# A change to a kernel

A Trainium2 kernel in raw Bass for eight cores. Each change is traced through the code before it is run; then its result is given, and at the end why.

## The inputs

The reference program's inputs, by name, type and shape, before any split over the cores:

~~~text
x: float32 [32, 256, 256]
ctx_1024: float32 [32, 256, 256]
itok_BxS2_4_31999: int32 [32, 256]
ctxb_2048x64: float32 [32, 256, 64]
L0_xattn_A: float32 [64, 64]
L0_xattn_Bmat: float32 [256, 64]
L0_xattn_Cmat: float32 [64, 256]
L0_xattn_W_in: float32 [256, 256]
L0_xattn_b_in: float32 [256]
L0_xattn_W_qkv: float32 [768, 256]
L0_xattn_b_qkv: float32 [768]
L0_xattn_W_o: float32 [256, 256]
L0_xattn_b_o: float32 [256]
L0_xattn_W_prog: float32 [256, 64]
L0_xattn_b_prog: float32 [256]
L0_xattn_g1: float32 [256]
L0_xattn_beta1: float32 [256]
L0_xattn_g2: float32 [256]
L0_xattn_beta2: float32 [256]
~~~

## The kernel

This version passes the check below. Parts that the changes do not touch are left out, as marked.

~~~python
from contextlib import ExitStack
import concourse.bass as bass
from concourse import mybir
F32 = mybir.dt.float32
F32R = mybir.dt.float32r
ALU = mybir.AluOpType
ACT = mybir.ActivationFunctionType
AX = mybir.AxisListType
P = 128
EPS = 1e-5
CORES = 8
def xattn_seq_kernel(nc, x, ctx_in, probs, wkvT, wqT, vectors, pack, rows, wprog, out):
    B, T, H = x.shape
    PR = probs.shape[2]
    S = PR
    HD = 32
    NH = H // HD
    NG = H // P
    NJ = P // HD
    NC = T // P
    SCALE = float(HD) ** -0.5
    TO = P // B
    NK = T // TO
    HV = HD + 1
    NS = 3
    assert TO == 32 and 2 * S == P and pack.shape[1] == 2 * NG * H + NG * S + H + S
    stack = ExitStack()
    with stack:
        def sb(name, shape, dt=F32):
            return stack.enter_context(nc.sbuf_tensor(name, shape, dt))
        def sem(name):
            return stack.enter_context(nc.semaphore(name))
        def sems(name, n):
            return [sem(f"{name}{i}") for i in range(n)]
        ident = sb("ident", [P, P])
# ... lines 36 to 38 left out
        sel_batch = sb("sel_batch", [P, B])
# ... lines 40 to 43 left out
        packed = sb("packed", [P, 2 * NG * H + NG * S + H + S])
# ... lines 45 to 47 left out
        prob_part = sb("prob_part", [P, PR])
        prob_meanT = sb("prob_meanT", [PR, B, TO])
        wu_raw = sb("wu_raw", [P, NG, S])
        wu = sb("wu", [P, NG, S])
# ... lines 52 to 54 left out
        win_nat = packed[:, NG * H:2 * NG * H].rearrange("p (m h) -> p m h", m=NG)
        bmat = packed[:, 2 * NG * H:2 * NG * H + NG * S].rearrange("p (m s) -> p m s", m=NG)
        c2 = packed[:, 2 * NG * H + NG * S:2 * NG * H + NG * S + H]
        aT2 = packed[:, 2 * NG * H + NG * S + H:]
        g1, beta1, bq, bk, bv, g2, beta2, b_in = [vecs[:, i] for i in range(8)]
# ... lines 60 to 69 left out
        neg_max = sb("neg_max", [P, NG, NC, P])
        neg_maxT = [sb(f"neg_maxT{i}", [P, NG, T], F32R) for i in range(2)]
# ... lines 72 to 79 left out
        oT_first = sb("oT_first", [P, NG, P])
# ... lines 81 to 87 left out
        out_sb = sb("out_sb", [P, 2, H])
        yu = sb("yu", [P, NK, B, TO])
        unit = [stack.enter_context(nc.psum_tensor(f"unit{i}", [P, 4, T], F32)) for i in range(NS)]
        bank = [stack.enter_context(nc.psum_tensor(f"bank{i}", [P, 2, T], F32)) for i in range(2)]
        flat0 = bank[0][:].rearrange("p a b -> p (a b)")
        values_v = flat0[:, 0:NH * HV].rearrange("p (h d) -> p h d", d=HV)
        u_bank = bank[1][S:P, 1, 0:P]
        turn_bank = bank[1][:, 0, :].rearrange("p (g t) -> p g t", g=NG)
        y_bank = [bank[1][:, 1, :]] + [unit[2][:, 2, :]] * (NK - 1)
        z_bank = unit[0][0:S, 0, 0:B]
        out_bank = [unit[1][:, 2 * i, :] for i in range(2)]
        late_mod = unit[2][:, 3, :]
        late_bu = unit[2][S:P, 2, 0:1]
        clock_bank = unit[2][P - HD:P, 0:2].rearrange("p a b -> p (a b)")
        consts_pool = sem("consts_pool")
        consts_dve = sem("consts_dve")
        ones_done = sem("ones_done")
        v_ones = sem("v_ones")
        c_loaded = sems("c_loaded", B)
# ... lines 107 to 114 left out
        pack_in = sem("pack_in")
# ... lines 116 to 132 left out
        turned_psum = sem("turned_psum")
        setup_psum = sem("setup_psum")
        probs_summed = sem("probs_summed")
        sel_zero = sem("sel_zero")
        cT_done = sem("cT_done")
        xT_done = sem("xT_done")
        k_done = sem("k_done")
        q_done = sem("q_done")
        v_done = sem("v_done")
        turned_done = sem("turned_done")
        setup_done = sem("setup_done")
        score_psum = sems("score_psum", 2)
        max_done = sem("max_done")
        logit_psum = sems("logit_psum", 2)
        exp_done = sem("exp_done")
        first_psum = sem("first_psum")
        first_max_done = sem("first_max_done")
        first_bias_done = sem("first_bias_done")
# ... lines 151 to 156 left out
        oT_psum = sem("oT_psum")
        oT_done = sem("oT_done")
# ... lines 159 to 178 left out
        z_ready = sem("z_ready")
        y_ready = sem("y_ready")
        def wait(eng, s, value):
            if value > 0:
                eng.wait_ge(s, value)
        pairs = [("scores", 0, 0), ("scores", 0, 1), ("logits", 0, 0), ("scores", 1, 0), ("logits", 0, 1), ("scores", 1, 1),
                 ("logits", 1, 0), ("scores", 2, 0), ("logits", 1, 1), ("scores", 2, 1), ("logits", 2, 0), ("logits", 2, 1),
                 ("scores", 3, 0), ("scores", 3, 1), ("logits", 3, 0), ("logits", 3, 1)]
        def unit_number(what, s, g, u):
            return 2 * pairs.index((what, s, g)) + u
        def unit_of(what, s, g, u):
            return unit[unit_number(what, s, g, u) % NS]
        singles = [("context", 0), ("keys", 0), ("x", 0), ("queries", 0), ("context", 1), ("values", 0), ("keys", 1), ("x", 1),
                   ("turned", 0), ("queries", 1), ("context", 2), ("values", 1), ("turned", 1), ("x", 2), ("keys", 2),
                   ("context", 3), ("queries", 2), ("turned", 2), ("values", 2), ("x", 3), ("keys", 3), ("turned", 3),
                   ("queries", 3), ("first", 3), ("turned", 4), ("values", 3), ("turned", 5),
                   ("first values", 0), ("firstT", 3), ("turned", 6), ("setup", 0), ("turned", 7)]
        def bank_number(what, n):
            i = singles.index((what, n))
            if i < singles.index(("queries", 3)):
                return i % 2
            return 1 if what in ("first", "firstT", "setup") or (what, n) == ("turned", 5) else 0
        def bank_of(what, n):
            return bank[bank_number(what, n)]
        def bank_before(what, n):
            i = singles.index((what, n))
            same = [one for one in singles[:i] if bank_number(*one) == bank_number(what, n)]
            return same[-1] if same else None
        def single_read(what, n):
            return {"context": (cT_done, n + 1), "x": (xT_done, n + 1), "keys": (k_done, n + 1), "queries": (q_done, n + 1),
                    "values": (v_done, n + 1), "turned": (turned_done, n + 1), "setup": (setup_done, n + 1),
                    "first": (first_exp, 1), "firstT": (firstT_done, 1),
                    "first values": (o_done, 1)}[what]
        last_parts = [(slice(0, H // 2), out_bank[(NK - 1) % 2][:, 0:H // 2]), (slice(H // 2, H), turn_bank[:, 0])]
        block = stack.enter_context(nc.Block())
        @block.sync
        def _(sp):
            def load_c(b):
                sp.dma_start(c_in[:, b], ctx_in[b].rearrange("(c p) h -> p c h", p=P)).then_inc(c_loaded[b], 16)
            def load_x(b):
                sp.dma_start(x_in[:, b], x[b].rearrange("(c p) h -> p c h", p=P)).then_inc(x_loaded[b], 16)
            sp.dma_start(c_in[:, 0, 0], ctx_in[0, 0:P]).then_inc(c_first[0], 16)
            load_x(0)
            sp.dma_start(wkv[:, :, 0:H], wkvT[:, :, 0:H]).then_inc(wk_in, 16)
            sp.dma_start(wq[:], wqT).then_inc(wq_in, 16)
            load_c(1)
            sp.dma_start(wkv[:, :, H:2 * H], wkvT[:, :, H:2 * H]).then_inc(wv_in, 16)
            load_x(1)
            for b in range(2, B):
                load_c(b)
                load_x(b)
            sp.dma_start(packed[:], pack).then_inc(pack_in, 16)
            sp.dma_start(prob_in[:], probs.rearrange("b (k t) s -> (b k) t s", k=TO)).then_inc(progs_in, 16)
            sp.dma_start(wprogT[:], wprog).then_inc(progs_in, 16)
            sp.dma_start(row_in[:], rows.unsqueeze(0).broadcast_to([P, 2, H])).then_inc(rows_in, 16)
            for b in range(B):
                sp.dma_start(resid[TO * b:TO * b + TO], x[b].rearrange("(k t) h -> t k h", t=TO)).then_inc(resid_in, 16)
            for k in range(NK):
                sp.wait_ge(out_done, k + 1 + (k == NK - 1))
                sp.dma_start(out[:, TO * k:TO * k + TO], out_sb[:, k % 2]).then_inc(stored[k % 2], 16)
            for n in range(2):
                sp.wait_ge(stored[n], 16 * (NK // 2))
        @block.gpsimd
        def _(pool):
            pool.memset(ident[:], 0.0).then_inc(consts_pool, 1)
            pool.wait_ge(consts_pool, 1)
            pool.affine_select(out=ident[:], in_=ident[:], compare_op=ALU.not_equal, fill=1.0, base=0,
                               pattern=[[-1, P]], channel_multiplier=1).then_inc(consts_pool, 1)
            pool.memset(neg_max[:], 0.0).then_inc(consts_pool, 1)
            pool.wait_ge(consts_dve, 1)
            def deviations(b, first, moments, done):
                pool.wait_ge(moments, 1)
                pool.tensor_tensor(rstd1[:, b, first:first + 2], rstd1[:, b, first:first + 2], minus_half[:], ALU.pow)\
                    .then_inc(done, 1)
            def normalise(src, b, first, rstd, done):
                pool.wait_ge(rstd, 1)
                for c in range(NC):
                    m = first + c
                    last = pool.tensor_scalar(src[:, b, c], src[:, b, c], mv1[:, b, m, 0:1], rstd1[:, b, m:m + 1],
                                              ALU.subtract, ALU.mult)
                last.then_inc(done, 1)
            for b in range(B):
                deviations(b, 2, c_moments[b], c_rstd[b])
                if b == 0:
                    deviations(b, 0, x_moments[b], x_rstd[b])
                if b:
                    if b > 1:
                        normalise(c_in, b, 2, c_rstd[b], c_normed[b])
                    deviations(b, 0, x_moments[b], x_rstd[b])
                    normalise(x_in, b, 0, x_rstd[b], x_normed[b])
            pool.wait_ge(progs_in, 16 * 2)
            pool.tensor_tensor(prob_in[:, 0:4], prob_in[:, 0:4], prob_in[:, 4:8], ALU.add).then_inc(probs_summed, 1)
            pool.wait_ge(probs_summed, 1)
            pool.tensor_tensor(prob_in[:, 0:2], prob_in[:, 0:2], prob_in[:, 2:4], ALU.add).then_inc(probs_summed, 1)
            pool.wait_ge(probs_summed, 2)
            pool.tensor_tensor(prob_part[:], prob_in[:, 0], prob_in[:, 1], ALU.add).then_inc(probs_summed, 1)
            pool.wait_ge(rows_in, 16)
            pool.wait_ge(resid_in, 16 * B)
            pool.tensor_tensor(resid[:], resid[:], row_in[:, 0].unsqueeze(1).broadcast_to([P, NK, H]), ALU.add)\
                .then_inc(resid_pre, 1)
            for k in range(NK):
                pool.wait_ge(stats2_done, k + 1)
                pool.tensor_tensor(rstd2[:], rstd2[:], minus_half[:, 0:1], ALU.pow).then_inc(pool_pow2, 1)
                pool.wait_ge(norm2_done, k + 1)
                if k == 0:
                    pool.wait_ge(setup_done, 3)
                pool.tensor_tensor(resid[:, k], resid[:, k], mod[:], ALU.add).then_inc(base_done, 1)
        @block.scalar
        def _(act):
            act.dma_start(c_in[:, 0, 1], ctx_in[0, P:T]).then_inc(c_first[1], 16)
            act.dma_start(vecs[:], vectors).then_inc(vecs_in, 16)
            act.wait_ge(consts_dve, 2)
            act.activation(table_seed[:, 0:1], table_seed[:, 1:2], ACT.Exp)
            def context(b):
                act.wait_ge(vecs_in, 16)
                act.wait_ge(cT_psum, b + 1)
                for k in range(NG if b else 1):
                    last = act.activation(cnT[b % 2][:, k], bank_of("context", b)[:, k], ACT.Identity,
                                          scale=g1[:, k:k + 1], bias=beta1[:, k:k + 1])
                last.then_inc(cT_done, 1)
            def states(b):
                act.wait_ge(xT_psum, b + 1)
                for k in range(NG if b else 1):
                    last = act.activation(xnT[b % 2][:, k], bank_of("x", b)[:, k], ACT.Identity,
                                          scale=g1[:, k:k + 1], bias=beta1[:, k:k + 1])
                last.then_inc(xT_done, 1)
            def keys(b):
                act.wait_ge(k_psum, b + 1)
                for g in range(NG):
                    last = act.activation(kT[b][:, g], bank_of("keys", b)[:, g], ACT.Identity, bias=bk[:, g:g + 1])
                last.then_inc(k_done, 1)
            def queries(b):
                act.wait_ge(q_psum, b + 1)
                for g in range(NG):
                    last = act.activation(qT[b][:, g], bank_of("queries", b)[:, g], ACT.Identity, bias=bq[:, g:g + 1])
                last.then_inc(q_done, 1)
            def keep_values(b):
                act.wait_ge(v_psum, b + 1)
                act.wait_ge(v_ones, 1)
                for c in range(NC):
                    last = act.activation(v_aug[:, b, c, :, 0:HD],
                                          bank_of("values", b)[:, c].rearrange("p (h d) -> p h d", d=HD), ACT.Identity)
                last.then_inc(v_done, 1)
            def exponentials(s, g, u):
                act.wait_ge(logit_psum[u], 2 * (2 * s + g) + 2)
                act.activation(probs_exp[s][:, NJ * g + 2 * u:NJ * g + 2 * u + 2].rearrange("p j c t -> p (j c) t"),
                               unit_of("logits", s, g, u)[:], ACT.Exp, scale=SCALE).then_inc(exp_done, 1)
            def keep_maxima(s, g):
                act.wait_ge(turned_psum, 2 * s + g + 1)
                act.activation(neg_maxT[s % 2][:, g], bank_of("turned", 2 * s + g)[:, 0], ACT.Identity).then_inc(turned_done, 1)
            def turn_first():
                act.wait_ge(oT_psum, 1)
                for g in range(NG):
                    last = act.activation(oT_first[:, g], turn_bank[:, g], ACT.Identity, bias=bv[:, g:g + 1])
                last.then_inc(oT_done, 1)
            def first_exponentials():
                act.wait_ge(first_bias_done, 1)
                for g in range(NG):
                    last = act.activation(first_rows[:, g], bank_of("first", B - 1)[:, g], ACT.Exp,
                                          scale=SCALE, bias=first_bias[:, g:g + 1])
                last.then_inc(first_exp, 1)
            def keep_first():
                act.wait_ge(firstT_psum, 1)
                act.activation(first_probs[:].rearrange("p g c t -> p (g c) t"),
                               bank_of("firstT", B - 1)[:].rearrange("p a (c t) -> p (a c) t", t=P), ACT.Identity)\
                    .then_inc(firstT_done, 1)
            context(0)
# ... lines 346 to 368 left out
            exponentials(1, 1, 0)
            exponentials(1, 1, 1)
            first_exponentials()
            keep_values(3)
            exponentials(2, 0, 0)
            exponentials(2, 0, 1)
            keep_first()
            exponentials(2, 1, 0)
            exponentials(2, 1, 1)
            turn_first()
            keep_maxima(3, 0)
            for g in range(NG):
                for u in range(2):
                    exponentials(3, g, u)
            for t in range(1, T):
                act.wait_ge(z_ready, t)
                act.activation(yu[0:S, t // TO, :, t % TO], z_bank, ACT.Silu).then_inc(y_ready, 1)
        @block.vector
        def _(dve):
            dve.memset(minus_half[:], -0.5).then_inc(consts_dve, 1)
            dve.memset(table_seed[:], 0.0).then_inc(consts_dve, 1)
            dve.memset(ones[:], 1.0).then_inc(consts_dve, 1)
            dve.memset(sel_batch[:], 0.0).then_inc(sel_zero, 1)
            dve.wait_ge(sel_zero, 1)
            for b in range(B):
                dve.memset(sel_batch[TO * b:TO * b + TO, b:b + 1], 1.0 / T).then_inc(sel_zero, 1)
            dve.memset(v_aug[:, :, :, :, HD:HV], 1.0).then_inc(v_ones, 1)
            dve.memset(yu[0:S, 0, :, 0:1], 0.0).then_inc(y_ready, 1)
            dve.wait_ge(consts_dve, 3)
            dve.tensor_copy(ones_r[:], ones[:]).then_inc(ones_done, 1)
            def statistics(src, b, first, loaded, stat, moments):
                for c in range(NC):
                    dve.wait_ge(loaded[c % len(loaded)], 16)
                    ins = dve.bn_stats(stat1[:, b, first + c], src[:, b, c])
                ins.then_inc(stat, 1)
                dve.wait_ge(stat, 1)
                for c in range(NC):
                    ins = dve.bn_aggr(mv1[:, b, first + c], stat1[:, b, first + c])
                ins.then_inc(stat, 1)
                dve.wait_ge(stat, 2)
                dve.tensor_scalar(rstd1[:, b, first:first + 2], mv1[:, b, first:first + 2, 1], EPS, None, ALU.add)\
                    .then_inc(moments, 1)
            def context_statistics(b):
                statistics(c_in, b, 2, [c_loaded[b]] if b else c_first, c_stat[b], c_moments[b])
            def state_statistics(b):
                statistics(x_in, b, 0, [x_loaded[b]], x_stat[b], x_moments[b])
            def maximum(s, g, u):
                dve.wait_ge(score_psum[u], 2 * (2 * s + g) + 2)
                dve.wait_ge(consts_pool, 3)
                dve.tensor_reduce(neg_max[:, g, :, 2 * HD * u:2 * HD * u + 2 * HD:HD].rearrange("p c j -> p j c"),
                                  unit_of("scores", s, g, u)[:].rearrange("p (j c) t -> p j c t", c=NC),
                                  AX.X, ALU.max, negate=True).then_inc(max_done, 1)
            def keep_maxima(s, g):
                dve.wait_ge(turned_psum, 2 * s + g + 1)
                dve.tensor_copy(neg_maxT[s % 2][:, g], bank_of("turned", 2 * s + g)[:, 0]).then_inc(turned_done, 1)
            def normalise(src, b, first, rstd, done):
                dve.wait_ge(rstd, 1)
                for c in range(NC):
                    m = first + c
                    dve.tensor_scalar(src[:, b, c], src[:, b, c], mv1[:, b, m, 0:1], rstd1[:, b, m:m + 1],
                                      ALU.subtract, ALU.mult).then_inc(done, 1)
            context_statistics(0)
            state_statistics(0)
# ... lines 432 to 444 left out
            for g in range(NG):
                last = dve.tensor_scalar(qT[0][:, g], bank_of("queries", 0)[:, g], bq[:, g:g + 1], None, ALU.add)
            last.then_inc(q_done, 1)
            context_statistics(2)
            def divide_first():
                dve.wait_ge(o_psum, 2)
                dve.reciprocal(rinv[:], values_v[:, :, HD]).then_inc(dve_rinv, 1)
                dve.wait_ge(dve_rinv, 1)
                dve.tensor_tensor(o_sb[:], values_v[:, :, 0:HD], rinv[:].unsqueeze(2).broadcast_to([P, NH, HD]),
                                  ALU.mult).then_inc(o_done, 1)
            def divide(k):
                dve.wait_ge(later_psum, B * k)
                dve.reciprocal(rinv[:], values_v[:, :, HD]).then_inc(later_rinv, 1)
                dve.wait_ge(later_rinv, k)
                dve.tensor_tensor(o_sb[:], values_v[:, :, 0:HD], rinv[:].unsqueeze(2).broadcast_to([P, NH, HD]),
                                  ALU.mult).then_inc(later_o_done, 1)
            def keep_turned(k):
                dve.wait_ge(laterT_psum, NJ * k)
                dve.tensor_tensor(oT[:], turn_bank, bv.unsqueeze(2).broadcast_to([P, NG, P]), ALU.add).then_inc(laterT_done, 1)
            def setup_input():
                dve.wait_ge(setup_psum, 1)
                nat = bank_of("setup", 0)[:, 0, 0:NG * S].rearrange("p (k s) -> p k s", k=NG)
                for k in range(NG):
                    dve.tensor_scalar(wu[:, k], nat[:, k], g2[:, k:k + 1], None, ALU.mult)
                dve.tensor_copy(wu_raw[:], nat)
                dve.tensor_copy(prob_meanT[:], bank_of("setup", 0)[0:PR, 1, 0:B].unsqueeze(2).broadcast_to([PR, B, TO]))\
                    .then_inc(setup_done, 1)
            def setup_shift():
                dve.wait_ge(setup_psum, 2)
                dve.tensor_copy(bu[S:P, :], late_bu).then_inc(setup_done, 1)
            def setup_rows():
                dve.wait_ge(rows_in, 16)
                dve.tensor_tensor(mod[:], late_mod, row_in[:, 1], ALU.add).then_inc(setup_done, 1)
            def first_maximum():
                dve.wait_ge(first_psum, NJ)
                dve.tensor_reduce(first_max[:], bank_of("first", B - 1)[:], AX.X, ALU.max, negate=True)\
                    .then_inc(first_max_done, 1)
                dve.wait_ge(first_max_done, 1)
                dve.tensor_scalar(first_bias[:], first_max[:], SCALE, None, ALU.mult).then_inc(first_bias_done, 1)
            maximum(0, 0, 0)
            maximum(0, 0, 1)
# ... lines 486 to 493 left out
            maximum(1, 0, 1)
            keep_maxima(1, 0)
            maximum(1, 1, 0)
            maximum(1, 1, 1)
            keep_maxima(1, 1)
            maximum(2, 0, 0)
            maximum(2, 0, 1)
            first_maximum()
            keep_maxima(2, 0)
            maximum(2, 1, 0)
            maximum(2, 1, 1)
            keep_maxima(2, 1)
            setup_input()
            maximum(3, 0, 0)
            divide_first()
            maximum(3, 0, 1)
            maximum(3, 1, 0)
            maximum(3, 1, 1)
            def make_rows(k):
                dve.wait_ge(y_psum, B * (k + 1))
                dve.wait_ge(resid_pre, 1)
                dve.tensor_tensor(resid[:, k], y_bank[k], resid[:, k], ALU.add).then_inc(x1_done, 1)
                dve.wait_ge(x1_done, k + 1)
                dve.bn_stats(stat2[:], resid[:, k]).then_inc(dve_stat2, 1)
                dve.wait_ge(dve_stat2, k + 1)
                dve.bn_aggr(mv2[:], stat2[:]).then_inc(dve_mv2, 1)
                dve.wait_ge(dve_mv2, k + 1)
                dve.tensor_scalar(nmean2[:], mv2[:, 0:1], -1.0, None, ALU.mult)
                dve.tensor_scalar(rstd2[:], mv2[:, 1:2], EPS, None, ALU.add).then_inc(stats2_done, 1)
                if k == 0:
                    keep_maxima(B - 1, 1)
                dve.wait_ge(pool_pow2, k + 1)
                dve.tensor_scalar(xn2[:], resid[:, k], nmean2[:], rstd2[:], ALU.add, ALU.mult).then_inc(norm2_done, 1)
            def make_input(k):
                if k == 0:
                    setup_shift()
                dve.wait_ge(x2T_psum, NJ * (k + 1))
                dve.tensor_copy(xn2T[:], turn_bank).then_inc(x2T_done, 1)
                dve.wait_ge(u_psum, 2 * (k + 1))
                dve.tensor_scalar(yu[S:P, k].rearrange("p b t -> p (b t)"), u_bank, bu[S:P, :], None, ALU.add)\
                    .then_inc(u_done, 1)
            def output(k):
                dve.wait_ge(out_psum, B * (k + 1))
                dve.wait_ge(base_done, k + 1)
                wait(dve, stored[k % 2], 16 * (k // 2))
                dve.tensor_tensor(out_sb[:, k % 2], out_bank[k % 2], resid[:, k], ALU.add).then_inc(out_done, 1)
            make_rows(0)
            make_input(0)
            setup_rows()
            divide(1)
            for k in range(1, NK):
# ... lines 545 to 555 left out
            for n, (cols, src) in enumerate(last_parts):
                dve.wait_ge(out_psum, B * (NK - 1) + n + 1)
                dve.tensor_tensor(out_sb[:, k % 2, cols], src, resid[:, k, cols], ALU.add).then_inc(out_done, 1)
        @block.tensor
        def _(pe):
            def raise_clock(n):
                for _ in range(n):
                    pe.matmul(bank[0][:, 0, 0:P], ident[:], ident[:], start=True, stop=True)
            def take_bank(what, n):
                if bank_before(what, n):
                    pe.wait_ge(*single_read(*bank_before(what, n)))
                return bank_of(what, n)
            def take_units(what, s, g):
                for u in range(2):
                    i = unit_number(what, s, g, u)
                    if i >= NS:
                        before, s1, g1_ = pairs[(i - NS) // 2]
                        pe.wait_ge(max_done if before == "scores" else exp_done, 4 * s1 + 2 * g1_ + (i - NS) % 2 + 1)
            def transposes(src, b, halves, normed, by_block):
                for c in range(NC):
                    pe.wait_ge(normed, c + 1 if by_block else 1)
                    for k in range(NG):
                        last = pe.transpose(halves[k][:, P * c:P * c + P], src[:, b, c, P * k:P * k + P], ident[:])
                return last
            def context_transposed(b):
                dst = take_bank("context", b)
                halves = [dst[:, 0], unit[0][:, 0] if b == 0 else dst[:, 1]]
                transposes(c_in, b, halves, c_normed[b], b < 2).then_inc(cT_psum, 1)
            def x_transposed(b):
                dst = take_bank("x", b)
                halves = [dst[:, 0], unit[1][:, 0] if b == 0 else dst[:, 1]]
                transposes(x_in, b, halves, x_normed[b], b < 1).then_inc(xT_psum, 1)
            def keys(b):
                pe.wait_ge(wk_in, 16)
                pe.wait_ge(cT_done, b + 1)
                if b == 0:
                    pe.wait_ge(c_second_half, 1)
                dst = take_bank("keys", b)
                for g in range(NG):
                    for k in range(NG):
                        last = pe.matmul(dst[:, g], wkv[:, k, P * g:P * g + P], cnT[b % 2][:, k],
                                         start=(k == 0), stop=(k == NG - 1))
                last.then_inc(k_psum, 1)
            def queries(b):
                pe.wait_ge(wq_in, 16)
                pe.wait_ge(xT_done, b + 1)
                if b == 0:
                    pe.wait_ge(x_second_half, 1)
                dst = take_bank("queries", b)
                for g in range(NG):
                    for k in range(NG):
                        last = pe.matmul(dst[:, g], wq[:, k, P * g:P * g + P], xnT[b % 2][:, k],
                                         start=(k == 0), stop=(k == NG - 1))
                last.then_inc(q_psum, 1)
            def project_values(b):
                pe.wait_ge(wv_in, 16)
                dst = take_bank("values", b)
                for c in range(NC):
                    for k in range(NG):
                        last = pe.matmul(dst[:, c], cnT[b % 2][:, k, P * c:P * c + P], wkv[:, k, H:2 * H],
                                         start=(k == 0), stop=(k == NG - 1))
                last.then_inc(v_psum, 1)
            def head_rows(j):
                return slice(HD * j, HD * j + HD)
            def scores(s, g):
                pe.wait_ge(k_done, s + 1)
                pe.wait_ge(q_done, s + 1)
                take_units("scores", s, g)
                for c in range(NC):
                    for j in range(NJ):
                        prod = pe.matmul(unit_of("scores", s, g, j // 2)[:, 2 * (j % 2) + c],
                                         qT[s][head_rows(j), g, P * c:P * c + P], kT[s][head_rows(j), g],
                                         start=True, stop=True, tile_position=(HD * j, 0))
                        if c == NC - 1:
                            prod.then_inc(score_psum[j // 2], 1)
            def maxima(s, g):
                pe.wait_ge(max_done, 4 * s + 2 * g + 2)
                dst = take_bank("turned", 2 * s + g)
                for c in range(NC):
                    last = pe.transpose(dst[:, 0, P * c:P * c + P], neg_max[:, g, c], ident[:])
                last.then_inc(turned_psum, 1)
            def logits(s, g):
                pe.wait_ge(turned_done, 2 * s + g + 1)
                pe.wait_ge(ones_done, 1)
                take_units("logits", s, g)
                for c in range(NC):
                    for j in range(NJ):
                        pe.matmul(unit_of("logits", s, g, j // 2)[:, 2 * (j % 2) + c],
                                  kT[s][head_rows(j), g, P * c:P * c + P], qT[s][head_rows(j), g],
                                  start=True, stop=False, tile_position=(HD * j, 0))
                    for j in range(NJ):
                        prod = pe.matmul(unit_of("logits", s, g, j // 2)[:, 2 * (j % 2) + c],
                                         ones_r[head_rows(j)], neg_maxT[s % 2][head_rows(j), g],
                                         start=False, stop=True, tile_position=(HD * j, 0))
                        if c == NC - 1:
                            prod.then_inc(logit_psum[j // 2], 1)
            def setup_input():
                dst = take_bank("setup", 0)
                pe.wait_ge(pack_in, 16)
                for k in range(NG):
                    for m in range(NG):
                        pe.matmul(dst[:, 0, S * k:S * k + S], win_nat[:, m, P * k:P * k + P], bmat[:, m],
                                  start=(m == 0), stop=(m == NG - 1))
                pe.wait_ge(probs_summed, 3)
                pe.wait_ge(sel_zero, 1 + B)
                pe.matmul(dst[0:PR, 1, 0:B], prob_part[:], sel_batch[:], start=True, stop=True).then_inc(setup_psum, 1)
            def setup_last():
                pe.wait_ge(setup_done, 1)
                pe.wait_ge(exp_done, 4 * (B - 1) + 2)
                for k in range(NG):
                    pe.matmul(late_bu, wu_raw[:, k], beta2[:, k:k + 1], start=(k == 0), stop=False)
                for m in range(NG):
                    pe.matmul(late_bu, bmat[:, m], b_in[:, m:m + 1], start=False, stop=(m == NG - 1))
                pe.matmul(late_mod, prob_meanT[:].rearrange("p b t -> p (b t)"), wprogT[:], start=True, stop=True)\
                    .then_inc(setup_psum, 1)
            def first_scores():
                e = B - 1
                pe.wait_ge(k_done, e + 1)
                pe.wait_ge(q_done, e + 1)
                dst = take_bank("first", e)
                for g in range(NG):
                    for j in range(NJ):
                        prod = pe.matmul(dst[head_rows(j), g], qT[e][head_rows(j), g, 0:TO], kT[e][head_rows(j), g],
                                         start=True, stop=True, tile_position=(HD * j, HD * j))
                        if g == NG - 1:
                            prod.then_inc(first_psum, 1)
            def first_transposed():
                pe.wait_ge(first_exp, 1)
                dst = take_bank("firstT", B - 1)
                for g in range(NG):
                    for c in range(NC):
                        last = pe.transpose(dst[:, g, P * c:P * c + P], first_rows[:, g, P * c:P * c + P], ident[:])
                last.then_inc(firstT_psum, 1)
            def values_first(first):
                for h in range(NH):
                    g, j = divmod(h, NJ)
                    for c in range(NC):
                        for b in (first, first + 1):
                            if b == B - 1:
                                weights = first_probs[:, g, c, TO * j:TO * j + TO]
                            else:
                                weights = probs_exp[b][:, h, c, 0:TO]
                            last = pe.matmul(values_v[TO * b:TO * b + TO, h], weights, v_aug[:, b, c, h],
                                             start=(c == 0), stop=(c == NC - 1), tile_position=(0, TO * b))
                last.then_inc(o_psum, 1)
            def values(k, b, h, c):
                prod = pe.matmul(values_v[TO * b:TO * b + TO, h], probs_exp[b][:, h, c, TO * k:TO * k + TO],
                                 v_aug[:, b, c, h], start=(c == 0), stop=(c == NC - 1), tile_position=(0, TO * b))
                if h == NH - 1 and c == NC - 1:
                    prod.then_inc(later_psum, 1)
            def two_batches(k, first, heads):
                for h in heads:
                    for c in range(NC):
                        for b in (first, first + 1):
                            values(k, b, h, c)
            def half_head(k, n):
                if n == 0:
                    pe.wait_ge(later_o_done, k - 1)
                for b in range(B):
                    values(k, b, n // NC, n % NC)
            def out_transposed():
                pe.wait_ge(o_done, 1)
                for g in range(NG):
                    last = pe.transpose(turn_bank[:, g], o_sb[:].rearrange("p h d -> p (h d)")[:, P * g:P * g + P],
                                        ident[:])
                last.then_inc(oT_psum, 1)
            def first_project(part):
                cols, g = slice(H // 2 * (part // 2), H // 2 * (part // 2) + H // 2), part % 2
                if part == 0:
                    pe.wait_ge(oT_done, 1)
                prod = pe.matmul(y_bank[0][:, cols], oT_first[:, g], woT[:, g, cols], start=(g == 0), stop=(g == NG - 1))
                if part == 3:
                    prod.then_inc(y_psum, B)
            def first_norm_transposed():
                pe.wait_ge(norm2_done, 1)
                for g in range(NG):
                    last = pe.transpose(turn_bank[:, g], xn2[:, P * g:P * g + P], ident[:])
                last.then_inc(x2T_psum, NJ)
            def scan_input(k, g):
                if g == 0:
                    pe.wait_ge(x2T_done, k + 1)
                for i in range(2):
                    prod = pe.matmul(u_bank[HD * i:HD * i + HD], wu[:, g, HD * i:HD * i + HD], xn2T[:, g],
                                     start=(g == 0), stop=(g == NG - 1), tile_position=(0, S + HD * i))
                    if g == NG - 1:
                        prod.then_inc(u_psum, 1)
            def keep_clock_tiled(columns):
                pe.matmul(clock_bank[:, 0:columns], aT2[:, 0:HD], woT[:, 0, 0:columns], start=True, stop=True,
                          tile_position=(0, P - HD))
            def turned(src, g, done):
                for i in range(NJ):
                    at = P * g + HD * i
                    prod = pe.matmul(turn_bank[HD * i:HD * i + HD, g], src[:, at:at + HD], ident[:],
                                     start=True, stop=True, tile_position=(0, HD * i))
                    if g == NG - 1:
                        prod.then_inc(done, 1)
            def o_turned(k, g):
                if g == 0:
                    pe.wait_ge(later_o_done, k)
                    pe.wait_ge(u_done, k)
                turned(o_sb[:].rearrange("p h d -> p (h d)"), g, laterT_psum)
            def norm_turned(k, g):
                if g == 0:
                    pe.wait_ge(norm2_done, k + 1)
                turned(xn2[:], g, x2T_psum)
            def project(k, part):
                n, g = divmod(part, 2)
                if part == 0:
                    pe.wait_ge(laterT_done, k)
                cols = slice(H // 2 * n, H // 2 * n + H // 2)
                for b in range(B):
                    prod = pe.matmul(y_bank[k][TO * b:TO * b + TO, cols], oT[:, g, TO * b:TO * b + TO], woT[:, g, cols],
                                     start=(g == 0), stop=(g == NG - 1), tile_position=(0, TO * b))
                    if part == 3:
                        prod.then_inc(y_psum, 1)
            def output(k, n):
                if n == 0:
                    wait(pe, out_done, k - 1)
                cols = slice(H // 2 * n, H // 2 * n + H // 2)
                for b in range(B):
                    prod = pe.matmul(out_bank[k % 2][TO * b:TO * b + TO, cols], yu[:, k, b], c2[:, cols],
                                     start=True, stop=True, tile_position=(0, TO * b))
                    if n == 1:
                        prod.then_inc(out_psum, 1)
# ... lines 780 to 808 left out
            keys(3)
            maxima(1, 1)
            scores(2, 0)
            queries(3)
            logits(1, 1)
            first_scores()
            maxima(2, 0)
            scores(2, 1)
            project_values(3)
            logits(2, 0)
            maxima(2, 1)
            take_bank("first values", 0)
            pe.wait_ge(exp_done, 8)
            pe.wait_ge(v_done, B)
            values_first(0)
            first_transposed()
            logits(2, 1)
            setup_input()
            scores(3, 0)
            pe.wait_ge(exp_done, 12)
            pe.wait_ge(firstT_done, 1)
            values_first(2)
            scores(3, 1)
            pe.wait_ge(setup_done, 1)
            out_transposed()
            maxima(3, 0)
            for part in range(4):
                first_project(part)
            logits(3, 0)
            maxima(3, 1)
            logits(3, 1)
            setup_last()
            first_norm_transposed()
            two_batches(1, 0, range(0, 3))
            scan_input(0, 0)
            scan_input(0, 1)
            two_batches(1, 0, range(3, 8))
            pe.wait_ge(exp_done, 4 * B)
            def values_beside(k, parts):
                for n in parts:
                    half_head(k, n)
                keep_clock_tiled(192 if len(parts) < 2 else 160)
            def beside_step_first(at):
                parts = {10: 0, 13: 1, 18: 2, 19: 3, 20: 4, 21: 5, 22: 6, 23: 7, 24: 8, 25: 9, 28: 10, 31: 11}
                if 1 <= at < 9:
                    two_batches(1, 2, [at - 1])
                    keep_clock_tiled(160)
                elif at in (11, 12):
# ... lines 857 to 918 left out
            for t in range(1, T):
                k, at = t // TO + 1, t % TO
                pe.wait_ge(y_ready, t)
                if (t - 1) % TO == 0:
                    pe.wait_ge(u_done, (t - 1) // TO + 1)
                for i in range(2):
                    z = pe.matmul(z_bank[HD * i:HD * i + HD], aT2[:, HD * i:HD * i + HD],
# ... lines 926 to 938 left out
_BATCHED = ["x", "ctx_1024", "ctxb_2048x64"]
def kernel(**inputs):
# ... lines 941 to 946 left out
    H = w["W_o"].shape[0]
    def halves(a):
        return a.reshape(2, 128, a.shape[1]).transpose(1, 0, 2)
    def column(v):
        return v.reshape(2, 128).T
# ... lines 952 to 967 left out
        for core in range(CORES):
# ... lines 969 to 971 left out
        for core in range(CORES):
            maps[core][f"in_{name}"] = a
    for name in _BATCHED + list(shared):
        one = maps[0][f"in_{name}"]
        args.append(nc.dram_tensor(f"in_{name}", one.shape, mb.dt.from_np(one.dtype), kind="ExternalInput").ap())
    out = nc.dram_tensor("out_0", (share,) + given["x"].shape[1:], mb.dt.float32, kind="ExternalOutput").ap()
# ... lines 978 to 981 left out
~~~

## The check

Each version is built for the chip and then run in the instruction-level simulator with its race detector on. The run must end, and the outputs must be finite and agree with the reference within bounds. A version can fail by a data race, a semaphore race, a deadlock, NaN or inf, wrong values, a read of memory that it has not written, or a refusal by the build. The simulator fills memory that was never written with NaN and refuses most reads of bytes that still belong to an earlier tile.

## Change 1, to the kernel above

~~~diff
--- before.py
+++ after.py
@@ -141,6 +141,7 @@
         v_done = sem("v_done")
         turned_done = sem("turned_done")
         setup_done = sem("setup_done")
+        wu_done = sem("wu_done")
         score_psum = sems("score_psum", 2)
         max_done = sem("max_done")
         logit_psum = sems("logit_psum", 2)
@@ -182,8 +183,8 @@
             if value > 0:
                 eng.wait_ge(s, value)
         pairs = [("scores", 0, 0), ("scores", 0, 1), ("logits", 0, 0), ("scores", 1, 0), ("logits", 0, 1), ("scores", 1, 1),
-                 ("logits", 1, 0), ("scores", 2, 0), ("logits", 1, 1), ("scores", 2, 1), ("logits", 2, 0), ("logits", 2, 1),
-                 ("scores", 3, 0), ("scores", 3, 1), ("logits", 3, 0), ("logits", 3, 1)]
+                 ("logits", 1, 0), ("scores", 2, 0), ("logits", 1, 1), ("scores", 2, 1), ("logits", 2, 0), ("scores", 3, 0),
+                 ("logits", 2, 1), ("scores", 3, 1), ("logits", 3, 0), ("logits", 3, 1)]
         def unit_number(what, s, g, u):
             return 2 * pairs.index((what, s, g)) + u
         def unit_of(what, s, g, u):
@@ -192,14 +193,16 @@
                    ("turned", 0), ("queries", 1), ("context", 2), ("values", 1), ("turned", 1), ("x", 2), ("keys", 2),
                    ("context", 3), ("queries", 2), ("turned", 2), ("values", 2), ("x", 3), ("keys", 3), ("turned", 3),
                    ("queries", 3), ("first", 3), ("turned", 4), ("values", 3), ("turned", 5),
-                   ("first values", 0), ("firstT", 3), ("turned", 6), ("setup", 0), ("turned", 7)]
+                   ("first values", 0), ("firstT", 3), ("turned", 6), ("setup", 0)]
         def bank_number(what, n):
             i = singles.index((what, n))
             if i < singles.index(("queries", 3)):
                 return i % 2
-            return 1 if what in ("first", "firstT", "setup") or (what, n) == ("turned", 5) else 0
+            return 1 if what in ("first", "firstT") or (what, n) in (("turned", 5), ("turned", 6)) else 0
         def bank_of(what, n):
             return bank[bank_number(what, n)]
+        def turned_place(n):
+            return unit_of("logits", B - 1, 1, 0)[:, 0] if n == 2 * B - 1 else bank_of("turned", n)[:, 0]
         def bank_before(what, n):
             i = singles.index((what, n))
             same = [one for one in singles[:i] if bank_number(*one) == bank_number(what, n)]
@@ -281,7 +284,7 @@
                 pool.tensor_tensor(rstd2[:], rstd2[:], minus_half[:, 0:1], ALU.pow).then_inc(pool_pow2, 1)
                 pool.wait_ge(norm2_done, k + 1)
                 if k == 0:
-                    pool.wait_ge(setup_done, 3)
+                    pool.wait_ge(setup_done, 4)
                 pool.tensor_tensor(resid[:, k], resid[:, k], mod[:], ALU.add).then_inc(base_done, 1)
         @block.scalar
         def _(act):
@@ -325,12 +328,7 @@
                                unit_of("logits", s, g, u)[:], ACT.Exp, scale=SCALE).then_inc(exp_done, 1)
             def keep_maxima(s, g):
                 act.wait_ge(turned_psum, 2 * s + g + 1)
-                act.activation(neg_maxT[s % 2][:, g], bank_of("turned", 2 * s + g)[:, 0], ACT.Identity).then_inc(turned_done, 1)
-            def turn_first():
-                act.wait_ge(oT_psum, 1)
-                for g in range(NG):
-                    last = act.activation(oT_first[:, g], turn_bank[:, g], ACT.Identity, bias=bv[:, g:g + 1])
-                last.then_inc(oT_done, 1)
+                act.activation(neg_maxT[s % 2][:, g], turned_place(2 * s + g), ACT.Identity).then_inc(turned_done, 1)
             def first_exponentials():
                 act.wait_ge(first_bias_done, 1)
                 for g in range(NG):
@@ -372,10 +370,9 @@
             keep_values(3)
             exponentials(2, 0, 0)
             exponentials(2, 0, 1)
-            keep_first()
             exponentials(2, 1, 0)
             exponentials(2, 1, 1)
-            turn_first()
+            keep_first()
             keep_maxima(3, 0)
             for g in range(NG):
                 for u in range(2):
@@ -420,7 +417,7 @@
                                   AX.X, ALU.max, negate=True).then_inc(max_done, 1)
             def keep_maxima(s, g):
                 dve.wait_ge(turned_psum, 2 * s + g + 1)
-                dve.tensor_copy(neg_maxT[s % 2][:, g], bank_of("turned", 2 * s + g)[:, 0]).then_inc(turned_done, 1)
+                dve.tensor_copy(neg_maxT[s % 2][:, g], turned_place(2 * s + g)).then_inc(turned_done, 1)
             def normalise(src, b, first, rstd, done):
                 dve.wait_ge(rstd, 1)
                 for c in range(NC):
@@ -452,6 +449,9 @@
                 dve.wait_ge(dve_rinv, 1)
                 dve.tensor_tensor(o_sb[:], values_v[:, :, 0:HD], rinv[:].unsqueeze(2).broadcast_to([P, NH, HD]),
                                   ALU.mult).then_inc(o_done, 1)
+            def turn_first():
+                dve.wait_ge(oT_psum, 1)
+                dve.tensor_tensor(oT_first[:], turn_bank, bv.unsqueeze(2).broadcast_to([P, NG, P]), ALU.add).then_inc(oT_done, 1)
             def divide(k):
                 dve.wait_ge(later_psum, B * k)
                 dve.reciprocal(rinv[:], values_v[:, :, HD]).then_inc(later_rinv, 1)
@@ -464,15 +464,17 @@
             def setup_input():
                 dve.wait_ge(setup_psum, 1)
                 nat = bank_of("setup", 0)[:, 0, 0:NG * S].rearrange("p (k s) -> p k s", k=NG)
-                for k in range(NG):
-                    dve.tensor_scalar(wu[:, k], nat[:, k], g2[:, k:k + 1], None, ALU.mult)
-                dve.tensor_copy(wu_raw[:], nat)
+                dve.tensor_copy(wu_raw[:], nat).then_inc(setup_done, 1)
+                dve.tensor_tensor(wu[:], nat, g2.unsqueeze(2).broadcast_to([P, NG, S]), ALU.mult).then_inc(wu_done, 1)
+            def setup_mean():
+                dve.wait_ge(setup_psum, 2)
                 dve.tensor_copy(prob_meanT[:], bank_of("setup", 0)[0:PR, 1, 0:B].unsqueeze(2).broadcast_to([PR, B, TO]))\
                     .then_inc(setup_done, 1)
             def setup_shift():
-                dve.wait_ge(setup_psum, 2)
+                dve.wait_ge(setup_psum, 3)
                 dve.tensor_copy(bu[S:P, :], late_bu).then_inc(setup_done, 1)
             def setup_rows():
+                dve.wait_ge(setup_psum, 4)
                 dve.wait_ge(rows_in, 16)
                 dve.tensor_tensor(mod[:], late_mod, row_in[:, 1], ALU.add).then_inc(setup_done, 1)
             def first_maximum():
@@ -503,12 +505,13 @@
             maximum(2, 1, 0)
             maximum(2, 1, 1)
             keep_maxima(2, 1)
-            setup_input()
             maximum(3, 0, 0)
-            divide_first()
             maximum(3, 0, 1)
             maximum(3, 1, 0)
+            divide_first()
             maximum(3, 1, 1)
+            turn_first()
+            keep_maxima(3, 1)
             def make_rows(k):
                 dve.wait_ge(y_psum, B * (k + 1))
                 dve.wait_ge(resid_pre, 1)
@@ -520,15 +523,16 @@
                 dve.wait_ge(dve_mv2, k + 1)
                 dve.tensor_scalar(nmean2[:], mv2[:, 0:1], -1.0, None, ALU.mult)
                 dve.tensor_scalar(rstd2[:], mv2[:, 1:2], EPS, None, ALU.add).then_inc(stats2_done, 1)
-                if k == 0:
-                    keep_maxima(B - 1, 1)
                 dve.wait_ge(pool_pow2, k + 1)
                 dve.tensor_scalar(xn2[:], resid[:, k], nmean2[:], rstd2[:], ALU.add, ALU.mult).then_inc(norm2_done, 1)
             def make_input(k):
                 if k == 0:
-                    setup_shift()
+                    setup_input()
                 dve.wait_ge(x2T_psum, NJ * (k + 1))
                 dve.tensor_copy(xn2T[:], turn_bank).then_inc(x2T_done, 1)
+                if k == 0:
+                    setup_mean()
+                    setup_shift()
                 dve.wait_ge(u_psum, 2 * (k + 1))
                 dve.tensor_scalar(yu[S:P, k].rearrange("p b t -> p (b t)"), u_bank, bu[S:P, :], None, ALU.add)\
                     .then_inc(u_done, 1)
@@ -630,9 +634,11 @@
                             prod.then_inc(score_psum[j // 2], 1)
             def maxima(s, g):
                 pe.wait_ge(max_done, 4 * s + 2 * g + 2)
-                dst = take_bank("turned", 2 * s + g)
+                if (s, g) != (B - 1, 1):
+                    take_bank("turned", 2 * s + g)
+                dst = turned_place(2 * s + g)
                 for c in range(NC):
-                    last = pe.transpose(dst[:, 0, P * c:P * c + P], neg_max[:, g, c], ident[:])
+                    last = pe.transpose(dst[:, P * c:P * c + P], neg_max[:, g, c], ident[:])
                 last.then_inc(turned_psum, 1)
             def logits(s, g):
                 pe.wait_ge(turned_done, 2 * s + g + 1)
@@ -654,18 +660,22 @@
                 pe.wait_ge(pack_in, 16)
                 for k in range(NG):
                     for m in range(NG):
-                        pe.matmul(dst[:, 0, S * k:S * k + S], win_nat[:, m, P * k:P * k + P], bmat[:, m],
-                                  start=(m == 0), stop=(m == NG - 1))
+                        last = pe.matmul(dst[:, 0, S * k:S * k + S], win_nat[:, m, P * k:P * k + P], bmat[:, m],
+                                         start=(m == 0), stop=(m == NG - 1))
+                last.then_inc(setup_psum, 1)
                 pe.wait_ge(probs_summed, 3)
                 pe.wait_ge(sel_zero, 1 + B)
                 pe.matmul(dst[0:PR, 1, 0:B], prob_part[:], sel_batch[:], start=True, stop=True).then_inc(setup_psum, 1)
-            def setup_last():
+            def setup_shift():
                 pe.wait_ge(setup_done, 1)
                 pe.wait_ge(exp_done, 4 * (B - 1) + 2)
                 for k in range(NG):
                     pe.matmul(late_bu, wu_raw[:, k], beta2[:, k:k + 1], start=(k == 0), stop=False)
                 for m in range(NG):
-                    pe.matmul(late_bu, bmat[:, m], b_in[:, m:m + 1], start=False, stop=(m == NG - 1))
+                    last = pe.matmul(late_bu, bmat[:, m], b_in[:, m:m + 1], start=False, stop=(m == NG - 1))
+                last.then_inc(setup_psum, 1)
+            def setup_rows():
+                pe.wait_ge(setup_done, 3)
                 pe.matmul(late_mod, prob_meanT[:].rearrange("p b t -> p (b t)"), wprogT[:], start=True, stop=True)\
                     .then_inc(setup_psum, 1)
             def first_scores():
@@ -733,6 +743,7 @@
                 last.then_inc(x2T_psum, NJ)
             def scan_input(k, g):
                 if g == 0:
+                    pe.wait_ge(wu_done, 1)
                     pe.wait_ge(x2T_done, k + 1)
                 for i in range(2):
                     prod = pe.matmul(u_bank[HD * i:HD * i + HD], wu[:, g, HD * i:HD * i + HD], xn2T[:, g],
@@ -817,32 +828,33 @@
             project_values(3)
             logits(2, 0)
             maxima(2, 1)
+            scores(3, 0)
             take_bank("first values", 0)
             pe.wait_ge(exp_done, 8)
             pe.wait_ge(v_done, B)
             values_first(0)
+            logits(2, 1)
             first_transposed()
-            logits(2, 1)
-            setup_input()
-            scores(3, 0)
+            scores(3, 1)
+            maxima(3, 0)
             pe.wait_ge(exp_done, 12)
             pe.wait_ge(firstT_done, 1)
             values_first(2)
-            scores(3, 1)
-            pe.wait_ge(setup_done, 1)
+            logits(3, 0)
             out_transposed()
-            maxima(3, 0)
+            maxima(3, 1)
             for part in range(4):
                 first_project(part)
-            logits(3, 0)
-            maxima(3, 1)
             logits(3, 1)
-            setup_last()
+            setup_input()
             first_norm_transposed()
-            two_batches(1, 0, range(0, 3))
+            setup_shift()
             scan_input(0, 0)
             scan_input(0, 1)
-            two_batches(1, 0, range(3, 8))
+            pe.wait_ge(setup_done, 2)
+            two_batches(1, 0, range(0, 2))
+            setup_rows()
+            two_batches(1, 0, range(2, 8))
             pe.wait_ge(exp_done, 4 * B)
             def values_beside(k, parts):
                 for n in parts:
~~~

### Trace

1. Hunks in order, no judgement.
- New semaphore `wu_done`.
- `pairs`: ("scores",3,0) moves before ("logits",2,1), which renumbers PSUM units.
- `singles`: ("turned",7) leaves; setup moves to bank 0 and turned 6 to bank 1. `turned_place(7)` is a slice of a logits unit.
- Pool waits `setup_done` 4 instead of 3.
- ACT: `turn_first` removed, `keep_first` moved later, `keep_maxima` reads `turned_place`.
- DVE: gains `turn_first`. `setup_input` is split into `setup_input` and `setup_mean`, with `wu` now a broadcast multiply. `setup_rows` gains a wait. `divide_first`, `keep_maxima(3, 1)` and `setup_input` move.
- PE: `maxima` handles (3,1) specially, `setup_input` increments twice, `setup_last` is split into `setup_shift` and `setup_rows`, `scan_input` waits `wu_done`, and the tail order changes.

2. Does the new `pairs` order match PE issue order? The new indices are 10 l20, 11 s30, 12 l21, 13 s31, 14 l30, 15 l31. PE issues logits(2,0), scores(3,0), logits(2,1), scores(3,1), logits(3,0), logits(3,1), the same order. Units:
- s30: numbers 22, 23, units 1, 2
- l21: 24, 25, units 0, 1
- s31: 26, 27, units 2, 0
- l30: 28, 29, units 1, 2
- l31: 30, 31, units 0, 1

`take_units` waits:
- s30: `max_done` 12, `exp_done` 9
- l21: `exp_done` 10, `max_done` 13
- s31: `max_done` 14, `exp_done` 11
- l30: `exp_done` 12, `max_done` 15
- l31: `max_done` 16, `exp_done` 13

Each value names the reader of the slot's former contents.

3. Can those waits form a cycle? `max_done` 13 needs `maximum(3, 0, 0)`, which follows `keep_maxima(2, 1)`; maxima(2,1) and scores(3,0) are already issued on PE. `max_done` 15 comes from `maximum(3, 1, 0)`, placed before `divide_first`. `divide_first` needs `o_psum` 2 from `values_first(2)`, which precedes logits(3,0). On ACT, `keep_first` needs `firstT_psum`; `first_transposed` follows logits(2,1), and it waits for `first_exp` 1 and for bank 1's turned 5, `turned_done` 6. No cycle appears in this stretch.

4. Is `turned_place(7)` free? It is `unit[30 % 3][:, 0]`, unit 0. Its former contents are number 27, s31 u=1, read by `maximum(3, 1, 1)`, which is `max_done` 16. `maxima(3, 1)` waits 4*3+2+2 = 16, so the slot is free. logits(3,1) waits `turned_done` 8 before overwriting it. ACT's seventh increment precedes DVE's eighth, because logits(3,0) waits 7 before maxima(3,1) is issued.

5. Banks. The predecessor of turned 6 in bank 1 is firstT (`firstT_done`). `out_transposed` overwrites the same bytes after logits(3,0) waited `turned_done` 7. `first_project` writes `y_bank[0]`, also in bank 1, after `oT_done`, which is DVE's read of `turn_bank`. Setup in bank 0 has "first values" before it, so it waits `o_done` 1. `two_batches` reuses bank 0 after `setup_done` 2, which DVE issues after all three setup reads. These accesses are ordered.

6. New operands. `g2.unsqueeze(2).broadcast_to([P, NG, S])` is an SBUF operand beside `nat` in PSUM. The Trainium skill's PSUM page allows a VectorE instruction at most one PSUM tensor input, and there is one. `turn_first` has the same form with `bv`. `wu` is read by `scan_input` after `wu_done` 1.

7. What waits went with the moved PE blocks? `setup_input` holds `pe.wait_ge(pack_in, 16)`. The old order was `setup_input()`, `scores(3, 0)`, `values_first(2)`, `out_transposed()`, then `first_project`. The new order runs `for part in range(4): first_project(part)`, then `logits(3, 1)`, then `setup_input()`. So `first_project` now comes before that wait.

8. Does `first_project` read bytes covered by `pack_in`? It multiplies `oT_first[:, g]` by `woT[:, g, cols]`. The definition of `woT` is left out. `packed` has 2*NG*H + NG*S + H + S columns: `win_nat` takes NG*H to 2*NG*H, then come `bmat`, `c2` and `aT2`. The first NG*H columns have no printed name, and `woT[:, g, cols]` has exactly NG by H shape. No printed DMA loads a `woT` tensor; the printed SP and ACT lists load wkv, wq, packed, prob_in, wprogT, row_in, resid, inputs and vecs. So `woT` is the head of `packed`, written by `sp.dma_start(packed[:], pack).then_inc(pack_in, 16)`.

9. Does something else order that DMA before `first_project`? Its own wait is `oT_done` 1. Following that back: DVE `turn_first` waits `oT_psum`, PE `out_transposed` waits `o_done`, and DVE `divide_first` waits `o_psum`. PE's earlier printed waits are `exp_done`, `v_done`, `turned_done`, `max_done`, `firstT_done` and the loads of the projections. None is `pack_in`. Pool waits `progs_in`, and its `probs_summed` is waited by PE only inside `setup_input`. Lines 780 to 808 are left out, but the old placement of the wait gave them no need for one. Could a later load's completion stand in? None that SP issues after `packed` is waited for by PE before `first_project`. Nothing printed orders the four matmuls' reads of `woT` after the DMA's write. If the DMA is late, the bytes are unwritten; either way the pair is unordered.

10. Remaining places: the setup split. PE increments `setup_psum` to 1 after the `win_nat` matmuls, then writes `dst[0:PR, 1, 0:B]`. DVE's `setup_input` waits only for 1 and reads `bank[0][:, 0, 0:NG * S]`. `bank[0]` is 2*256*4 = 2 KiB, one PSUM bank, and partitions 0 to 63 are shared. Does `make_rows(0)` order them? From other engines it waits for `y_psum`, `resid_pre` and `pool_pow2`, none after the mean matmul. The Trainium skill's PSUM page counts a TensorE write against a VectorE read in one bank and quadrant as a collision even at disjoint columns. So this pair is unordered too, though timing may keep it apart.

11. `setup_shift` and `setup_rows`. `late_bu` and `late_mod` share the second bank of unit 2. PE `setup_rows` waits `setup_done` 3, which is DVE's read of `late_bu`. `late_bu` itself waits `exp_done` 14, the last reader of l30 u=1 in unit 2. DVE's `setup_rows` waits `setup_psum` 4, and Pool's `setup_done` 4 follows `mod`. No deadlock: DVE runs setup_input, the x2T copy, setup_mean and setup_shift, and PE issues the matching work in a compatible order.

12. Weighing. The slot renumbering, bank moves and semaphore counts hold. Two orders are lost. The moved `setup_input` leaves `first_project` reading `woT` with no `pack_in` wait, met first in program order and unordered on every schedule. The split `setup_psum` then leaves a same-bank read and write unordered. A never-written read would need a late DMA, so it ranks behind. The forecast is a data race report, with the unprinted `woT` line and lines 780 to 808 as the main doubt.

Verdict before the run: it fails with a data race (chance of passing: 7 in 100).

### Result

The version failed with a data race.

~~~text
RaceCondition: Single-core race (core 0)
READ(packed) without proper synchronization with prior op WRITE(packed) that updates pack_in to 16, but this READ only waited on pack_in >= 0. The prior op is SDMA packets on HWDGE queue of SP (qSPDynamicHW) engines 0,1,2,3,4,5,6,7,8,9,10,11,12,13,14,15 (#11 on engine 0).
Prior Instruction I-63 :  SP DMACopy out=[dt.float32@packed_set:[[1472, 128], [1, 1472]]] in=[dt.float32@in_pack_set:[[1472, 128], [1, 1472]]] queue=qSPDynamicHW mode=Copy oob_is_err=True cce_op=AluOpType.bypass single_packet=False ant_dge_precooked=True  update:S[pack_in]+=16
Current Instruction I-1681 :  PE Matmult wait:S[oT_done]>=1 out=[dt.float32@bank1_set+256:[[512, 128], [1, 128]]] in=[dt.float32@packed_set:[[1472, 128], [1, 128]], dt.float32@oT_first_set:[[256, 128], [1, 128]]] start_tensor_calc=True stop_tensor_calc=False tile_size=(128, 128) tile_position=(0, 0) 
~~~

## Trying a fix

Steps 7 to 9 found it: I-1681 is part 0 of `first_project`, its `packed` operand is `woT`, and I-63 updates `pack_in`. A `pack_in` wait of 16 belongs at part 0. Step 10's bank 0 pair is mended too, by making DVE wait for `setup_psum` 2.

~~~diff
--- before.py
+++ after.py
@@ -463,5 +463,5 @@
                 dve.tensor_tensor(oT[:], turn_bank, bv.unsqueeze(2).broadcast_to([P, NG, P]), ALU.add).then_inc(laterT_done, 1)
             def setup_input():
-                dve.wait_ge(setup_psum, 1)
+                dve.wait_ge(setup_psum, 2)
                 nat = bank_of("setup", 0)[:, 0, 0:NG * S].rearrange("p (k s) -> p k s", k=NG)
                 dve.tensor_copy(wu_raw[:], nat).then_inc(setup_done, 1)
@@ -733,4 +733,5 @@
                 cols, g = slice(H // 2 * (part // 2), H // 2 * (part // 2) + H // 2), part % 2
                 if part == 0:
+                    pe.wait_ge(pack_in, 16)
                     pe.wait_ge(oT_done, 1)
                 prod = pe.matmul(y_bank[0][:, cols], oT_first[:, g], woT[:, g, cols], start=(g == 0), stop=(g == NG - 1))
~~~

All 16 increments of the load now precede the first read of `woT`. The mean matmul now precedes DVE's reads of bank 0. Neither wait closes a cycle: the SP load needs no engine, and `probs_summed` 3 comes before Pool's loop, while PE reaches both `setup_psum` increments without waiting for DVE's `setup_input`. The totals are unchanged. A fault hidden by the first, perhaps in left-out lines, is the remaining risk, and it is modest. Chance of passing: 86 in 100.

The patched version failed with a data race.

~~~text
RaceCondition: Single-core race (core 0)
READ(bu) without proper synchronization with prior op WRITE(bu) which is DVE instruction #100, but this READ is only synchronized with DVE instructions through #98.
Prior Instruction I-985 : DVE TensorCopy wait:S[setup_psum]>=3 out=[dt.float32@bu_set+64:[[1, 64], [1, 1]]] in=[dt.float32@unit2_set+66048:[[1024, 64], [1, 1]]]  update:S[setup_done]++1
Current Instruction I-987 : DVE TensorScalarPtr wait:S[u_psum]>=2 out=[dt.float32@yu_set+65536:[[1024, 64], [1, 128]]] in=[dt.float32@bank1_set+33024:[[512, 64], [1, 128]], dt.float32@bu_set+64:[[1, 64], [1, 1]]] op0=AluOpType.add reverse0=False op1=AluOpType.bypass reverse1=False apply_transpose=False is_tensor_scalar_addr=False is_scalar_tensor_tensor=False is_tensor_tensor_scan=False negate_second_output=False  update:S[u_done]++1
~~~

### A second try, on top of the first

The race on `packed` is gone; another that it hid now shows. On DVE, #100 (I-985) is the copy of `late_bu` into `bu` in `setup_shift`, #99 the copy in `setup_mean`, and #98 the copy into `xn2T`. I-987 reads `bu` after `u_psum` 2, which PE gives after `x2T_done` 1. That chain reaches #98 only. Program order on one engine does not make a result visible to a later read. Before the change `setup_shift` stood ahead of the `xn2T` copy, so `x2T_done` covered `bu`; the change put it behind. The repair makes DVE wait for `setup_done` 3, the increment of #100 itself, before I-987. A wait at k = 0 keeps the new order and serves later steps. No other printed result of the moved setup code is read by DVE.

~~~diff
--- before.py
+++ after.py
@@ -534,4 +534,5 @@
                     setup_mean()
                     setup_shift()
+                    dve.wait_ge(setup_done, 3)
                 dve.wait_ge(u_psum, 2 * (k + 1))
                 dve.tensor_scalar(yu[S:P, k].rearrange("p b t -> p (b t)"), u_bank, bu[S:P, :], None, ALU.add)\
~~~

DVE now reads `bu` only after its write has completed. `setup_done` reaches 3 through earlier DVE instructions, and PE gives `setup_psum` 3 in `setup_shift` before it waits for `x2T_done`, so no cycle arises. The fourth increment still comes later, in `setup_rows`, so Pool's wait for 4 keeps its meaning. The remaining risk is a further fault in the reordered tail, where part of the code is left out. Chance of passing: 87 in 100.

The patched version passed the check.

The run confirms the three added or raised waits together; it was not made on a chip. The patch cures both reported races. Its `setup_psum` 2 wait, tested only with the others, gives up part of the split: DVE's `wu_raw` and `wu` work no longer overlaps the mean matmul. That leaves the waits in `setup_mean` and for `pack_in` in `setup_input` redundant. The first try took `woT` as `packed` though its definition is left out.

## Why change 1 failed

The deciding rule: a read of DMA-written bytes must be ordered after the DMA's completion, and the way that the DMA page gives is its full completion increment, by the reader's own wait or through a chain of waits. The passing kernel issued `setup_input()` before `first_project` on PE, so its `pe.wait_ge(pack_in, 16)` stood ahead of the read.

A chip can be harmed as well, because only the semaphore orders the load: a late one leaves PE reading bytes not yet landed, though by that point the load has likely arrived (not run).

The second fault has its own rule: a DVE instruction that reads what an earlier DVE instruction wrote needs a wait that covers the write or an explicit drain between the two, as program order does not suffice.

The trace in hindsight. The forecast was right, by the real cause. Steps 7 to 9 decided it. Step 8 inferred `woT` from the first columns, which have no printed name, and step 9 partly rested on lines 780 to 808; the message's `packed` operand bears out the first and its "pack_in >= 0" the second. Step 9's list of PE's earlier printed waits is incomplete: `k_done` and `q_done`, for example, are missing. No missing one orders the load, so the conclusion stands.

Step 12 is false in "Two orders are lost": the order of `bu` is lost too, as the second run showed. Step 11 looked at `setup_shift` for deadlock and for the sharing of a bank, and missed that DVE itself reads `bu`. Step 10's bank conflict was not reported in any run. By the code it is likely real, but the first try closed it before a run could show it alone; the patched version keeps that order.

To carry over. When a PE block that contains a DMA wait is moved later, list every later-issued reader of that load's tensor, through all its views, that the wait used to precede. Where one DVE block is moved past another, check also which same-engine writes the old semaphore chain covered.
